# A change to a kernel

A Trainium2 kernel in Tile. Each change is traced through the code before it is run; then its result is given, and at the end why.

## The reference

~~~python
import numpy as np
import jax
import jax.numpy as jnp
def _softmax(x, axis=-1):
    return jax.nn.softmax(x, axis=axis)
def _gelu(x):
    return jax.nn.gelu(x, approximate=True)
def _silu(x):
    return jax.nn.silu(x)
def _sigmoid(x):
    return jax.nn.sigmoid(x)
def _layernorm(x, axis=-1, eps=1e-05):
    m = jnp.mean(x, axis=axis, keepdims=True)
    v = jnp.var(x, axis=axis, keepdims=True)
    return (x - m) / jnp.sqrt(v + eps)
def _scatter_add(tgt, idx, src, axis=0):
    return tgt.at[idx].add(src)
def _segment_sum(src, seg, n):
    return jax.ops.segment_sum(src, seg, n)
kernel_name = 'mk_gnn_resnorm_d2_gnn_r16_6e7d3a'
def setup_inputs(seed: int=0):
    np.random.seed(seed)
    _w = jnp.asarray
    def _rec_inputs():
        import jax
        import jax.numpy as jnp
        _gk = jax.random.key(seed)
        x = -0.0006008 + 1.001 * jax.random.normal(jax.random.fold_in(_gk, 1), (6250, 256), jnp.float32)
        src = jax.random.randint(jax.random.fold_in(_gk, 2), (100000,), 0, 6250, jnp.int32)
        dst = jnp.minimum((6250 * jax.random.uniform(jax.random.fold_in(_gk, 3), (100000,)) ** 2.0).astype(jnp.int32), 99999)
        _o = jnp.argsort(dst, stable=True)
        src = src[_o]
        dst = dst[_o]
        edge_attr_64 = -9.77346e-05 + 0.999888 * jax.random.normal(jax.random.fold_in(_gk, 12), (100000, 64), jnp.float32)
        return (x, src, dst, edge_attr_64)
    x, src, dst, edge_attr_64 = _rec_inputs()
    def _L0_gnn_setup():
        import jax, jax.numpy as jnp
        import numpy as np
        N_NODES = 625
        N_EDGES = 20000
        D = 256
        key = jax.random.key(seed)
        k1, k2, k3, k4, k5 = jax.random.split(key, 5)
        x = jax.random.normal(k1, (N_NODES, D), dtype=jnp.float32)
        src = jax.random.randint(k2, (N_EDGES,), 0, N_NODES, dtype=jnp.int32)
        dst = jax.random.randint(k3, (N_EDGES,), 0, N_NODES, dtype=jnp.int32)
        s = 1.0 / np.sqrt(D)
        theta_w = jax.random.uniform(k4, (D, D), jnp.float32, -s, s)
        theta_b = jnp.zeros((D,), jnp.float32)
        phi_w = jax.random.uniform(k5, (D, D), jnp.float32, -s, s)
        phi_b = jnp.zeros((D,), jnp.float32)
        return {'x': x, 'src': src, 'dst': dst, 'theta_w': theta_w, 'theta_b': theta_b, 'phi_w': phi_w, 'phi_b': phi_b}
    _L0_gnn_all = _L0_gnn_setup()
    _L0_gnn_in = {k: v for k, v in _L0_gnn_all.items() if k in ('theta_w', 'theta_b', 'phi_w', 'phi_b')}
    del _L0_gnn_all
    def _L1_gnn_setup():
        import jax, jax.numpy as jnp
        import numpy as np
        N_NODES = 3125
        N_EDGES = 50000
        FEAT = 256
        EDIM = 64
        OUT = 256
        key = jax.random.key(seed)
        ks = jax.random.split(key, 12)
        s_in = 1.0 / np.sqrt(FEAT)
        s_u = 1.0 / np.sqrt(OUT + EDIM)
        s_ro = 1.0 / np.sqrt(OUT)
        return {'x': jax.random.normal(ks[0], (N_NODES, FEAT), jnp.float32), 'he': jax.random.normal(ks[1], (N_EDGES, EDIM), jnp.float32), 'src': jax.random.randint(ks[2], (N_EDGES,), 0, N_NODES, jnp.int32), 'dst': jax.random.randint(ks[3], (N_EDGES,), 0, N_NODES, jnp.int32), 'W_in': jax.random.normal(ks[4], (FEAT, OUT), jnp.float32) * s_in, 'b_in': jnp.zeros((OUT,), jnp.float32), 'W_u0': jax.random.normal(ks[5], (OUT + EDIM, OUT), jnp.float32) * s_u, 'b_u0': jnp.zeros((OUT,), jnp.float32), 'W_u1': jax.random.normal(ks[6], (OUT + EDIM, OUT), jnp.float32) * s_u, 'b_u1': jnp.zeros((OUT,), jnp.float32), 'W_ro': jax.random.normal(ks[7], (OUT, OUT), jnp.float32) * s_ro, 'b_ro': jnp.zeros((OUT,), jnp.float32)}
    _L1_gnn_all = _L1_gnn_setup()
    _L1_gnn_in = {k: v for k, v in _L1_gnn_all.items() if k in ('W_in', 'b_in', 'W_u0', 'b_u0', 'W_u1', 'b_u1', 'W_ro', 'b_ro')}
    del _L1_gnn_all
    return {'x': x, 'src': src, 'dst': dst, 'edge_attr_64': edge_attr_64, 'L0_gnn_theta_w': _L0_gnn_in['theta_w'], 'L0_gnn_theta_b': _L0_gnn_in['theta_b'], 'L0_gnn_phi_w': _L0_gnn_in['phi_w'], 'L0_gnn_phi_b': _L0_gnn_in['phi_b'], 'L1_gnn_W_in': _L1_gnn_in['W_in'], 'L1_gnn_b_in': _L1_gnn_in['b_in'], 'L1_gnn_W_u0': _L1_gnn_in['W_u0'], 'L1_gnn_b_u0': _L1_gnn_in['b_u0'], 'L1_gnn_W_u1': _L1_gnn_in['W_u1'], 'L1_gnn_b_u1': _L1_gnn_in['b_u1'], 'L1_gnn_W_ro': _L1_gnn_in['W_ro'], 'L1_gnn_b_ro': _L1_gnn_in['b_ro']}
def reference(x, src, dst, edge_attr_64, L0_gnn_theta_w, L0_gnn_theta_b, L0_gnn_phi_w, L0_gnn_phi_b, L1_gnn_W_in, L1_gnn_b_in, L1_gnn_W_u0, L1_gnn_b_u0, L1_gnn_W_u1, L1_gnn_b_u1, L1_gnn_W_ro, L1_gnn_b_ro):
    import jax
    import jax.numpy as jnp
    def _L0_gnn_ref(x, src, dst, theta_w, theta_b, phi_w, phi_b):
        import jax, jax.numpy as jnp
        import numpy as np
        N_NODES = 625
        N_EDGES = 20000
        D = 256
        x_src = x[src]
        x_dst = x[dst]
        theta_x = (x_dst - x_src) @ theta_w.T + theta_b
        phi_x = x_src @ phi_w.T + phi_b
        e = jax.nn.relu(theta_x + phi_x)
        out = jax.ops.segment_max(e, dst, num_segments=x.shape[0])
        return jnp.where(jnp.isfinite(out), out, 0.0)
    def _L1_gnn_ref(x, he, src, dst, W_in, b_in, W_u0, b_u0, W_u1, b_u1, W_ro, b_ro):
        import jax, jax.numpy as jnp
        import numpy as np
        N_NODES = 3125
        N_EDGES = 50000
        FEAT = 256
        EDIM = 64
        OUT = 256
        n = x.shape[0]
        hv = x @ W_in + b_in
        deg = jax.ops.segment_sum(jnp.ones_like(dst, jnp.float32), dst, num_segments=n)
        has_in = (deg > 0)[:, None]
        for W, b in ((W_u0, b_u0), (W_u1, b_u1)):
            m = jnp.concatenate([hv[src], he], axis=-1)
            m = jax.nn.relu(m @ W + b)
            msg = jax.ops.segment_max(m, dst, num_segments=n)
            hv = jnp.where(has_in, msg + hv, hv)
        return jax.nn.relu(hv @ W_ro + b_ro)
    x = _layernorm(x + _L0_gnn_ref(x, src, dst, L0_gnn_theta_w, L0_gnn_theta_b, L0_gnn_phi_w, L0_gnn_phi_b), axis=-1)
    x = _layernorm(x + _L1_gnn_ref(x, edge_attr_64, src, dst, L1_gnn_W_in, L1_gnn_b_in, L1_gnn_W_u0, L1_gnn_b_u0, L1_gnn_W_u1, L1_gnn_b_u1, L1_gnn_W_ro, L1_gnn_b_ro), axis=-1)
    return x
_drawn_inputs = setup_inputs
def setup_inputs(seed=0):
    import zlib
    import numpy as np
    out = dict(_drawn_inputs(seed))
    spreads = {'L0_gnn_theta_b': (0.0, 0.1),
     'L0_gnn_phi_b': (0.0, 0.1),
     'L1_gnn_b_in': (0.0, 0.1),
     'L1_gnn_b_u0': (0.0, 0.1),
     'L1_gnn_b_u1': (0.0, 0.338),
     'L1_gnn_b_ro': (0.0, 0.315)}
    factors = {}
    for name, (base, spread) in spreads.items():
        noise = np.random.default_rng([zlib.crc32(name.encode()), seed]).standard_normal(out[name].shape)
        drawn = base * np.exp(spread * noise) if base else spread * noise
        out[name] = jnp.asarray(drawn.astype(out[name].dtype))
    for name, factor in factors.items():
        out[name] = (out[name] * factor).astype(out[name].dtype)
    return out
~~~

## The kernel

This version passes the check below. Parts that the changes do not touch are left out, as marked.

~~~python
from contextlib import ExitStack
import concourse.bass as bass
import concourse.tile as tile
from concourse import mybir
from concourse._compat import with_exitstack
from concourse.ap import dram_disjoint_views
F32 = mybir.dt.float32
BF16 = mybir.dt.bfloat16
I32 = mybir.dt.int32
AF = mybir.ActivationFunctionType
OP = mybir.AluOpType
AX = mybir.AxisListType
PSUM = bass.MemoryType.PSUM
DRAM = bass.MemoryType.DRAM
P = 128
N = 6250
D = 256
DE = 64
E = 100000
NT = 49
K = 8
GE = P * K
NG = -(-E // GE)
EP = NG * GE
STEPS = EP // P
W = DE + 2
# ... lines 27 to 40 stand in the diff
        return max(b for b in range(NB) if P * FIRST[b] <= max(p, 0))
    return near(P * t, -SLACK), near(P * (t + 1), SLACK)
SPAN = [span(t) for t in range(NT)]
@with_exitstack
def any_order(
    ctx: ExitStack, tc: tile.TileContext, x, xT, src, dst, he, th_wT, th_b, ph_wT, ph_b,
    w_in, b_in, w_u0, b_u0, w_u1, b_u1, w_ro, b_ro, out,
):
    nc = tc.nc
    const = ctx.enter_context(tc.tile_pool(name="any_const", bufs=1))
    dram = ctx.enter_context(tc.tile_pool(name="any_dram", bufs=1, space=DRAM))
    psum = ctx.enter_context(tc.tile_pool(name="any_psum", bufs=2, space=PSUM))
    jmp = const.tile([P, P], I32)
    nc.gpsimd.iota(jmp, pattern=[[1, P]], base=0, channel_multiplier=-1)
    ident = const.tile([P, P], F32)
    nc.vector.tensor_scalar(ident, jmp, 0.0, None, OP.is_equal)
    below = const.tile([P, P], F32)
    nc.vector.tensor_scalar(below, jmp, 0.0, None, OP.is_lt)
    above = const.tile([P, P], F32)
    nc.vector.tensor_scalar(above, jmp, 0.0, None, OP.is_gt)
    part_i = const.tile([P, 1], I32)
    nc.gpsimd.iota(part_i, pattern=[[0, 1]], base=0, channel_multiplier=1)
    part = const.tile([P, 1], F32)
    nc.vector.tensor_copy(part, part_i)
    col_i = const.tile([P, P], I32)
    nc.gpsimd.iota(col_i, pattern=[[1, P]], base=0, channel_multiplier=0)
    col = const.tile([P, P], BF16)
    nc.vector.tensor_copy(col, col_i)
    ones = const.tile([P, NT], F32)
    nc.vector.memset(ones, 1.0)
    eps = const.tile([P, 1], F32)
    nc.vector.memset(eps, EPS)
    low = const.tile([P, D], F32)
    nc.vector.memset(low, -BIG)
    rows = nc.dram_tensor("any_rows", [EP, W], F32, kind="Internal").ap()
    ways = dram_disjoint_views(rows, K)
    S = dram.tile([EP, D], F32, name="S_any")
    table = [dram.tile([N, D], F32, name=f"any_table{r}") for r in range(3)]
# ... lines 79 to 81 left out
    has = const.tile([P, NT], F32)
    end_i = const.tile([P, NT], I32)
    car_i = const.tile([P, NT], I32)
    lim = const.tile([P, STEPS], F32)
    lim2 = const.tile([P, P], F32)
    order = const.tile([P, STEPS, 2], I32)
    def height(t):
        return min(P, N - t * P)
    def broadcast(v, name):
        t = const.tile([P, D], F32, name=name)
        nc.scalar.dma_start(t, v.partition_broadcast(P))
        return t
    def weight(w, name):
        t = const.tile([P, 2, D], F32, name=name)
        nc.scalar.dma_start(t, w.rearrange("(k p) f -> p k f", p=P))
        return t
    tb = broadcast(th_b, "tb")
    pb = broadcast(ph_b, "pb")
    nc.vector.tensor_add(tb, tb, pb)
    bin_sb = broadcast(b_in, "bin_sb")
    bu = [broadcast(b_u0, "bu0"), broadcast(b_u1, "bu1")]
    bro = broadcast(b_ro, "bro")
    win_sb = weight(w_in, "win_sb")
    wu = [weight(w_u0[:D, :], "wu0"), weight(w_u1[:D, :], "wu1")]
    wro_sb = weight(w_ro, "wro_sb")
    thph = const.tile([P, 2, 2, D], F32)
    nc.scalar.dma_start(thph[:, :, 1, :], th_wT.rearrange("(k p) f -> p k f", p=P))
    nc.scalar.dma_start(thph[:, :, 0, :], ph_wT.rearrange("(k p) f -> p k f", p=P))
    nc.vector.tensor_sub(thph[:, :, 0, :], thph[:, :, 0, :], thph[:, :, 1, :])
    whe = []
    for r, w in enumerate((w_u0, w_u1)):
        t = const.tile([P, 2, D], F32, name=f"whe{r}")
        nc.vector.memset(t, 0.0)
        for s in range(2):
            nc.scalar.dma_start(t[s * DE:(s + 1) * DE, s, :], w[D:, :])
        whe.append(t)
    with tc.tile_pool(name="any_sort1", bufs=1) as one, tc.tile_pool(name="any_sort", bufs=2) as pool:
        full = NG - 1
        rest = (E - full * GE) // K
        d_i = one.tile([P, NG, K], I32)
        s_i = one.tile([P, NG, K], I32)
        nc.vector.memset(d_i[:, full, :], PAD)
        nc.vector.memset(s_i[:, full, :], 0)
        for t, a in ((d_i, dst), (s_i, src)):
            nc.sync.dma_start(t[:, :full, :], a[:full * GE].rearrange("(g p j) -> p g j", p=P, j=K))
            nc.sync.dma_start(t[:rest, full, :], a[full * GE:].rearrange("(p j) -> p j", j=K))
        d_f = one.tile([P, NG * K], F32)
        nc.vector.tensor_copy(d_f, d_i.rearrange("p g j -> p (g j)"))
        bits = one.tile([P, NG * K], I32)
        lo = one.tile([P, NG * K], BF16)
        hi = one.tile([P, NG * K], BF16)
        nc.vector.tensor_scalar(bits, d_i.rearrange("p g j -> p (g j)"), P - 1, None, OP.bitwise_and)
        nc.vector.tensor_copy(lo, bits)
        nc.vector.tensor_scalar(bits, d_i.rearrange("p g j -> p (g j)"), 7, None, OP.arith_shift_right)
        nc.vector.tensor_copy(hi, bits)
        def one_hot(g):
            cut = slice(g * K, (g + 1) * K)
            ol = pool.tile([P, K, P], BF16, name="ol")
            nc.vector.tensor_tensor(ol, col.unsqueeze(1).to_broadcast([P, K, P]),
                                    lo[:, cut].unsqueeze(2).to_broadcast([P, K, P]), OP.is_equal)
            oh = pool.tile([P, K, NT], BF16, name="oh")
            nc.vector.tensor_tensor(oh, col[:, :NT].unsqueeze(1).to_broadcast([P, K, NT]),
                                    hi[:, cut].unsqueeze(2).to_broadcast([P, K, NT]), OP.is_equal)
            return ol, oh
        hist = psum.tile([P, 512], F32, tag="a", name="hist")
        for g in range(NG):
            ol, oh = one_hot(g)
            for j in range(K):
                nc.tensor.matmul(hist[:, :NT], ol[:, j, :], oh[:, j, :], start=(g == 0 and j == 0),
                                 stop=(g == NG - 1 and j == K - 1))
        cnt = one.tile([P, NT], F32)
        nc.vector.tensor_copy(cnt, hist[:, :NT])
        nc.vector.tensor_scalar(has, cnt, 0.0, None, OP.is_gt)
        incl = one.tile([P, NT], F32)
        nc.vector.tensor_tensor_scan(incl, ones, cnt, 0.0, OP.mult, OP.add)
        before = psum.tile([P, 512], F32, tag="a", name="before")
# ... lines 158 to 167 left out
        quot_i = one.tile([P, NT], I32)
        nc.vector.tensor_scalar(quot_i, end, 1.0 / STEPS, None, OP.mult)
# ... lines 170 to 173 left out
        nc.vector.scalar_tensor_tensor(over, owner, float(STEPS), end, OP.mult, OP.subtract)
# ... lines 175 to 186 left out
        for g in range(NG):
# ... lines 188 to 192 left out
            line = pool.tile([P, K, W], F32, name="line", bufs=4)
# ... lines 194 to 199 left out
            ol, oh = one_hot(g)
# ... lines 201 to 226 left out
            pos = pool.tile([P, K], I32, name="pos", bufs=4)
# ... lines 228 to 234 left out
        keep = one.tile([P, STEPS], F32)
# ... lines 236 to 250 left out
    node = ctx.enter_context(tc.tile_pool(name="any_node", bufs=1))
    x_sb = node.tile([P, NT, D], F32)
    h_sb = node.tile([P, NT, D], F32)
    early = ctx.enter_context(tc.tile_pool(name="any_early", bufs=1))
    for t in range(NT):
# ... lines 256 to 259 left out
        ps = psum.tile([P, 512], F32, tag="c", name="ps0", bufs=4)
# ... lines 261 to 267 left out
    work = ctx.enter_context(tc.tile_pool(name="any_work", bufs=2))
    def edges(r):
# ... lines 270 to 272 left out
        for c in range(STEPS // K):
            run = work.tile([P, K, D], F32, name="run", bufs=2)
            for j in range(K):
                s = c * K + j
                nc.gpsimd.indirect_dma_start(
                    out=run[:, j, :], out_offset=None, in_=table[r],
                    in_offset=bass.IndirectOffsetOnAxis(ap=order[:, s, 0:1], axis=0))
            if r > 0:
                hr = work.tile([P, K, DE], F32, name="hr", bufs=3)
                nc.scalar.dma_start(hr, R_v[:, c * K:(c + 1) * K, :DE])
                hp = psum.tile([P, 512], F32, tag="a", name="hp")
                for q in range(K // 2):
                    nc.tensor.transpose(hp[:, q * P:(q + 1) * P], hr[:, 2 * q:2 * q + 2, :].rearrange("p s f -> p (s f)"), ident)
                hT = work.tile([P, K // 2, P], F32, name="hT")
                nc.scalar.copy(hT.rearrange("p q e -> p (q e)"), hp)
                for q in range(K // 2):
                    ps = psum.tile([P, 512], F32, tag="c", name="psh", bufs=4)
                    nc.tensor.matmul(ps, hT[:, q, :], whe[r - 1].rearrange("p s f -> p (s f)"),
                                     start=True, stop=True)
                    two = run[:, 2 * q:2 * q + 2, :].rearrange("p s f -> p (s f)")
                    nc.vector.tensor_add(two, two, ps)
            for j in range(K):
                s = c * K + j
                if s:
                    nc.vector.scalar_tensor_tensor(run[:, j, :], prev, lim[:, s:s + 1], run[:, j, :],
# ... lines 298 to 300 left out
        lp = psum.tile([P, 512], F32, tag="b", name="lp")
        for k in range(2):
            nc.tensor.transpose(lp[:, k * P:(k + 1) * P], prev[:, k * P:(k + 1) * P], ident)
        cT = work.tile([P, 2, P], F32, name="cT")
        for k in range(2):
            nc.vector.tensor_tensor_scan(cT[:, k, :], lim2, lp[:, k * P:(k + 1) * P], -BIG, OP.min, OP.max)
        cp = psum.tile([P, 512], F32, tag="b", name="cp")
        for k in range(2):
            nc.tensor.transpose(cp[:, k * P:(k + 1) * P], cT[:, k, :], ident)
        cs = work.tile([P, D], F32, name="cs")
        nc.vector.tensor_copy(cs, cp[:, :D])
        nc.sync.dma_start(carry[r][:P, :], cs)
    def best(r, t, n):
        m = work.tile([P, D], F32, name="m", bufs=3)
        nc.gpsimd.indirect_dma_start(out=m[:n], out_offset=None, in_=S,
                                     in_offset=bass.IndirectOffsetOnAxis(ap=end_i[:n, t:t + 1], axis=0))
        v = work.tile([P, D], F32, name="v", bufs=3)
# ... lines 318 to 321 left out
    def norm(dest, a, n):
        st = work.tile([P, nc.vector.BN_STATS_DIM], F32, name="st")
        nc.vector.bn_stats(st[:n], a)
        mv = work.tile([P, nc.vector.BN_AGGR_DIM], F32, name="mv")
        nc.vector.bn_aggr(mv[:n], st[:n])
        sd = work.tile([P, 1], F32, name="sd")
        nc.scalar.activation(sd[:n], mv[:n, 1:2], AF.Sqrt, bias=eps[:n])
        rs = work.tile([P, 1], F32, name="rs")
        nc.vector.reciprocal(rs[:n], sd[:n])
        nc.vector.tensor_scalar(dest, a, mv[:n, 0:1], rs[:n], OP.subtract, OP.mult)
    def project(a, n, w):
        tp = psum.tile([P, 512], F32, tag="b", name="tp")
        for k in range(2):
            nc.tensor.transpose(tp[:, k * P:k * P + n], a[:, k * P:(k + 1) * P], ident[:n, :n])
        aT = work.tile([P, 2, P], F32, name="aT", bufs=3)
        nc.scalar.copy(aT[:, :, :n], tp[:, :2 * P].rearrange("p (k e) -> p k e", k=2)[:, :, :n])
        ps = psum.tile([P, 512], F32, tag="c", name="psp", bufs=4)
        for k in range(2):
            nc.tensor.matmul(ps[:n, :D], aT[:, k, :n], w[:, k, :], start=(k == 0), stop=(k == 1))
        return ps[:n, :D]
    def to_table(r, t, n):
        ps = project(h_sb[:n, t, :], n, wu[r - 1])
        g1 = work.tile([P, D], F32, name="g", bufs=3)
        nc.vector.tensor_add(g1[:n], ps, bu[r - 1][:n])
        nc.scalar.dma_start(table[r][t * P:t * P + n, :], g1[:n])
    edges(0)
    for t in range(NT):
        n = height(t)
        m = best(0, t, n)
        nc.vector.tensor_add(m[:n], m[:n], h_sb[:n, t, :])
        nc.vector.tensor_scalar(m[:n], m[:n], 0.0, has[:n, t:t + 1], OP.max, OP.mult)
        nc.vector.tensor_add(m[:n], m[:n], x_sb[:n, t, :])
        norm(x_sb[:n, t, :], m[:n], n)
        ps = project(x_sb[:n, t, :], n, win_sb)
        nc.vector.tensor_add(h_sb[:n, t, :], ps, bin_sb[:n])
        to_table(1, t, n)
    for r in (1, 2):
        edges(r)
        for t in range(NT):
            n = height(t)
            m = best(r, t, n)
            nc.vector.tensor_scalar(m[:n], m[:n], 0.0, has[:n, t:t + 1], OP.max, OP.mult)
            nc.vector.tensor_add(h_sb[:n, t, :], h_sb[:n, t, :], m[:n])
            if r == 1:
                to_table(2, t, n)
            else:
                ps = project(h_sb[:n, t, :], n, wro_sb)
                o = work.tile([P, D], F32, name="g", bufs=3)
                nc.vector.tensor_add(o[:n], ps, bro[:n])
                nc.vector.scalar_tensor_tensor(o[:n], o[:n], 0.0, x_sb[:n, t, :], OP.max, OP.add)
                y = work.tile([P, D], F32, name="y")
                norm(y[:n], o[:n], n)
                nc.sync.dma_start(out[t * P:t * P + n, :], y[:n])
@with_exitstack
def gnn_kernel(
    ctx: ExitStack, tc: tile.TileContext, x, xT, src, dst, he, th_wT, th_b, ph_wT, ph_b,
    w_in, b_in, w_u0, b_u0, w_u1, b_u1, w_ro, b_ro, pos, heT, xTn, xn, w_inT, out,
):
    nc = tc.nc
    const = ctx.enter_context(tc.tile_pool(name="const", bufs=1))
    dram = ctx.enter_context(tc.tile_pool(name="dram", bufs=1, space=DRAM))
    table = [dram.tile([ROWS, D], F32, name=f"table{r}") for r in range(3)]
    jmp = const.tile([P, P], I32)
    nc.gpsimd.iota(jmp, pattern=[[1, P]], base=0, channel_multiplier=-1)
    ident = const.tile([P, P], F32)
    nc.vector.tensor_scalar(ident, jmp, 0.0, None, OP.is_equal)
    above = const.tile([P, P], F32)
    nc.vector.tensor_scalar(above, jmp, 0.0, None, OP.is_gt)
    every = const.tile([P, P], F32)
    nc.vector.memset(every, 1.0)
    col_i = const.tile([P, P], I32)
    nc.gpsimd.iota(col_i, pattern=[[1, P]], base=0, channel_multiplier=0)
    col = const.tile([P, P], BF16)
    nc.vector.tensor_copy(col, col_i)
    col_f = const.tile([P, P], F32)
    nc.vector.tensor_copy(col_f, col_i)
    floor = const.tile([1, NB], F32)
    nc.vector.memset(floor, 0.0)
    ceil = const.tile([1, NB], F32)
    nc.vector.memset(ceil, float(PAD))
    for b in range(1, NB):
        done = [t for t in range(NT) if SPAN[t][1] < b]
        ahead = [t for t in range(NT) if SPAN[t][0] >= b]
        if done:
            nc.vector.memset(floor[:, b:b + 1], float(P * (done[-1] + 1)))
        if ahead:
# ... lines 408 to 439 stand in the diff
            out_of = pro.tile([1, 2, NB], F32, name="out_of", bufs=1)
            nc.vector.tensor_tensor(out_of[:, 0, :], fd[0:1, :], floor, OP.is_lt)
            nc.vector.tensor_tensor(out_of[:, 1, :], fd[0:1, :], ceil, OP.is_gt)
            bad = pro.tile([1, 1], F32, name="bad", bufs=1)
            nc.vector.tensor_reduce(bad, out_of.rearrange("p a b -> p (a b)"), AX.X, OP.max)
            nc.vector.tensor_max(downs[0:1, :], downs[0:1, :], bad)
# ... lines 446 to 452 stand in the diff
                "p (b s) -> p b s", s=BLOCKS[0]), AX.X, OP.min)
# ... lines 454 to 465 stand in the diff
                w = min(2, PART - i)
                ps = pps.tile([P, 512], F32, name="ps0")
                for q in range(w):
                    for k in range(2):
# ... lines 470 to 479 stand in the diff
        any_order(tc, x, xT, src, dst, he, th_wT, th_b, ph_wT, ph_b, w_in, b_in, w_u0, b_u0, w_u1, b_u1,
                  w_ro, b_ro, out)
    with cmp.Else():
        in_order(tc, locals())
@with_exitstack
def in_order(ctx: ExitStack, tc: tile.TileContext, g):
    nc = tc.nc
    table, ident, above, every, col, col_f = (g[n] for n in ("table", "ident", "above", "every", "col", "col_f"))
    whole, lim, lo, hi, s_s, fd, pd, ld, nd = (g[n] for n in ("whole", "lim", "lo", "hi", "s_s", "fd", "pd", "ld", "nd"))
    heT, xTn, xn, out = (g[n] for n in ("heT", "xTn", "xn", "out"))
    ctx.enter_context(tc.manual_schedule())
# ... lines 491 to 497 stand in the diff
    end_i = one.tile([P, NT], I32, name="end_i")
    eps = one.tile([P, 1], F32, name="eps")
    nc.vector.memset(eps, EPS)
    ones = one.tile([P, NT], F32, name="ones")
    nc.vector.memset(ones, 1.0)
    def weight(w, name):
        t = one.tile([P, 2, D], F32, name=name)
        nc.scalar.dma_start(t, w.rearrange("(k p) f -> p k f", p=P))
        return t
    def line(v, name):
        t = one.tile([1, D], F32, name=name)
        nc.scalar.dma_start(t, v.rearrange("(o f) -> o f", o=1))
        return t
    th = weight(g["th_wT"], "th")
    tb, pb = line(g["th_b"], "tb"), line(g["ph_b"], "pb")
    wcat = one.tile([P, 2, 2 * D], F32, name="wcat")
# ... lines 514 to 524 stand in the diff
    bro = line(g["b_ro"], "bro")
    whe = []
    for r, w in enumerate((g["w_u0"], g["w_u1"])):
        t = one.tile([P, 2, D], F32, name=f"whe{r}")
        nc.vector.memset(t, 0.0)
        for s in range(2):
            nc.scalar.dma_start(t[s * DE:(s + 1) * DE, s, :], w[D:, :])
        whe.append(t)
    link = one.tile([P, NB], F32, name="link")
    nc.vector.tensor_scalar(link, whole, 2.0 * BIG, -BIG, OP.mult, OP.add)
# ... lines 535 to 537 left out
    nid = one.tile([P, NB], F32, name="nid")
    def lanes():
        goes = one.tile([P, NB], F32, name="goes")
        nc.vector.tensor_tensor(goes, ld, nd, OP.is_equal)
        nc.vector.tensor_mul(goes, goes, whole)
        nc.vector.tensor_scalar(goes, goes, -1.0, 1.0, OP.mult, OP.add)
        cross = one.tile([P, NB], F32, name="cross")
        nc.vector.tensor_tensor(cross, fd, pd, OP.is_equal)
        nc.vector.tensor_mul(goes, goes, cross)
        nc.vector.scalar_tensor_tensor(nid, fd, 1.0, goes, OP.add, OP.mult)
        nc.vector.tensor_scalar(nid, nid, -1.0, None, OP.add)
    def fuse(i):
        ps = psum.tile([P, 512], F32, tag="pr", name="fuse_p")
        for k in range(2):
# ... lines 552 to 574 stand in the diff
        nc.vector.tensor_copy(cnt, hist[:, :NT])
        ps = psum.tile([P, 512], F32, tag="pr", name="sums")
        nc.tensor.matmul(ps[:, :NT], above, cnt, start=True, stop=True)
        nc.tensor.matmul(ps[:, 64:64 + NT], every, cnt, start=True, stop=True)
        sums.append(ps)
        nc.vector.tensor_scalar(has, cnt, 0.0, None, OP.is_gt)
    def ends_b():
        lower, total = sums[0][:, :NT], sums[0][:, 64:64 + NT]
        nc.vector.tensor_tensor_scan(incl, ones, total, 0.0, OP.mult, OP.add)
# ... lines 584 to 588 left out
    def stats(a, name):
        st = work.tile([P, nc.vector.BN_STATS_DIM], F32, name="st")
        nc.vector.bn_stats(st, a)
        mv = work.tile([P, nc.vector.BN_AGGR_DIM], F32, name="mv", bufs=4)
        nc.vector.bn_aggr(mv, st)
        sd = work.tile([P, 1], F32, name="sd", bufs=4)
        nc.scalar.activation(sd, mv[:, 1:2], AF.Sqrt, bias=eps)
        return mv, sd
    def norm(dest, a, mv, sd):
        nc.vector.reciprocal(sd, sd)
        nc.vector.tensor_scalar(dest, a, mv[:, 0:1], sd, OP.subtract, OP.mult)
    def turned(a):
        tp = psum.tile([P, 512], F32, tag="tp", name="tp")
        for k in range(2):
            nc.tensor.transpose(tp[:, k * P:(k + 1) * P], a[:, k * P:(k + 1) * P], ident)
        aT = work.tile([P, 2, P], F32, name="aT")
        nc.scalar.copy(aT.rearrange("p k e -> p (k e)"), tp[:, :2 * P])
        return aT
# ... lines 607 to 614 stand in the diff
        def at(slot, f, *a):
            tasks.setdefault(slot, []).append((f, a))
        S_w, S_r = S[r]
        carried_in = []
        pending = []
        def sources(s):
            if s % K == 0:
                runs[s // K] = work.tile([P, K, D], F32, name="run", bufs=4)
            nc.gpsimd.indirect_dma_start(
# ... lines 624 to 630 stand in the diff
            hp[i] = psum.tile([P, 512], F32, tag="he", name="hp", bufs=3)
            if r > 0:
                nc.tensor.matmul(hp[i], hT[c][:, q, :], whe[r - 1].rearrange("p s f -> p (s f)"), start=True, stop=False)
            nc.tensor.matmul(hp[i], ident, runs[c][:, 2 * q:2 * q + 2, :].rearrange("p s f -> p (s f)"),
                             start=(r == 0), stop=True)
        def over_lanes(b, last):
            lp = psum.tile([P, 512], F32, tag="tp", name="lp")
            nc.tensor.transpose(lp[:, 2 * P:3 * P], link[:, b:b + 1].to_broadcast([P, P]), ident)
            lim2 = work.tile([P, P], F32, name="lim2")
            nc.scalar.copy(lim2, lp[:, 2 * P:3 * P])
            for k in range(2):
                nc.tensor.transpose(lp[:, k * P:(k + 1) * P], last[:, k * P:(k + 1) * P], ident)
            to, of = cT[b % 2], cT[(b + 1) % 2]
            def scan():
                for k in range(2):
                    nc.vector.tensor_tensor_scan(to[:, k, 1:], lim2, lp[:, k * P:(k + 1) * P],
                                                 of[:, k, P:] if b else 0.0, OP.min, OP.max)
                if b:
                    nc.scalar.copy(to[:, :, 0:1], of[:, :, P:])
                else:
                    nc.vector.memset(to[:, :, 0:1], 0.0)
            def back():
                cp = psum.tile([P, 512], F32, tag="tp", name="cp")
                for k in range(2):
                    nc.tensor.transpose(cp[:, k * P:(k + 1) * P], to[:, k, :P], ident)
                carried_in.append(b)
                nc.scalar.copy(cs[:, b % KEPT, :D], cp[:, :D])
            at(FIRST[b] + BLOCKS[b], scan)
            at(FIRST[b] + BLOCKS[b] + 1, back)
        def node(t, g, b):
# ... lines 661 to 663 left out
            def rows():
                o["m"] = work.tile([P, D], F32, name="m", bufs=7)
                i = nc.gpsimd.indirect_dma_start(
                    out=o["m"], out_offset=None, in_=S_r[:P * (FIRST[SPAN[t][1]] + BLOCKS[SPAN[t][1]]), :],
                    in_offset=bass.IndirectOffsetOnAxis(ap=end_i[:, t:t + 1], axis=0))
                for w in pending:
                    tc.add_manual_dep(i.ins, w.ins.name, mybir.DependencyInfo(
                        mybir.DependencyClass.Sync, mybir.DependencyReason.DATA), reason="rows of S")
                pending.clear()
            def picks():
                o["pick"] = []
                for blk in range(SPAN[t][0], SPAN[t][1] + 1):
                    p = work.tile([P, P], F32, name="pick", bufs=4)
                    nc.vector.tensor_scalar(p, col_f, nid[:, blk:blk + 1], float(-P * t), OP.subtract, OP.is_equal)
                    o["pick"].append((blk, p))
            def carried():
                assert max(carried_in) - SPAN[t][0] < KEPT
                o["v"] = psum.tile([P, 512], F32, tag="v", name="v", bufs=1)
# ... lines 682 to 698 stand in the diff
            def first_d():
                o["mv"] = stats(o["m"], "m")
            def first_e():
# ... lines 702 to 713 stand in the diff
            def next_b():
                nc.vector.tensor_add(h_sb[:, t, :], h_sb[:, t, :], o["m"])
                o["aT"] = turned(h_sb[:, t, :])
            def next_c():
                o["ps"] = times(o["aT"], wu1 if r == 1 else wro, bu1 if r == 1 else bro, D)
# ... lines 719 to 746 stand in the diff
            at(8, lanes)
            for i in range(2):
                at(10 + i, fuse, i)
            at(12, fuse_b)
            for i in range(NT // PART):
                at(14 + 8 * i, lambda i=i: nc.sync.dma_start(x_sb[:, i * PART:(i + 1) * PART, :],
                                                             xn[:, i * PART:(i + 1) * PART, :]))
            for c in range(NG):
                at(3 * c + 4, count, c)
            begin = 3 * NG + 6
            at(begin - 2, ends_a)
            at(begin - 1, ends_b)
        gap = (4, 4, 6)[r]
# ... lines 760 to 772 stand in the diff
            c, j = divmod(s, K)
            if r > 0:
                if s == 0:
                    for i in range(4):
                        features(i)
                elif j == 0 and c + 3 < NG:
# ... lines 779 to 785 stand in the diff
            if s > FIRST[blk]:
                nc.vector.scalar_tensor_tensor(cur, prev, lim[:, s:s + 1], row, OP.min, OP.max)
# ... lines 788 to 797 stand in the diff
            for f, a in tasks.pop(s, ()):
                f(*a)
        while tasks:
            for f, a in tasks.pop(min(tasks)):
                f(*a)
    for r in range(3):
        sweep(r)
def kernel(x, src, dst, edge_attr_64, L0_gnn_theta_w, L0_gnn_theta_b, L0_gnn_phi_w, L0_gnn_phi_b,
           L1_gnn_W_in, L1_gnn_b_in, L1_gnn_W_u0, L1_gnn_b_u0, L1_gnn_W_u1, L1_gnn_b_u1,
           L1_gnn_W_ro, L1_gnn_b_ro):
    import numpy as np
    import concourse.bacc as bacc
# ... lines 810 to 816 stand in the diff
    d, p, s = laid(dst, PAD), laid(dst, PAD, -1), laid(src, 0)
    flat = np.concatenate([b.reshape(-1) for b in d])
    nxt = np.concatenate([flat[1:], np.full(1, -1, flat.dtype)])
    edge = [np.stack([b[:, 0] for b in d], 1), np.stack([b[:, 0] for b in p], 1), np.stack([b[:, -1] for b in d], 1),
# ... lines 821 to 827 stand in the diff
        ("theta_wT", np.asarray(L0_gnn_theta_w).T), ("theta_b", L0_gnn_theta_b),
        ("phi_wT", np.asarray(L0_gnn_phi_w).T), ("phi_b", L0_gnn_phi_b),
        ("W_in", L1_gnn_W_in), ("b_in", L1_gnn_b_in), ("W_u0", L1_gnn_W_u0), ("b_u0", L1_gnn_b_u0),
        ("W_u1", L1_gnn_W_u1), ("b_u1", L1_gnn_b_u1), ("W_ro", L1_gnn_W_ro), ("b_ro", L1_gnn_b_ro),
        ("pos", pos), ("heT", heT), ("xTn", xn.T.reshape(2, P, ROWS).transpose(1, 0, 2)),
        ("xn", xn.reshape(NT, P, D).transpose(1, 0, 2)), ("W_inT", np.asarray(L1_gnn_W_in).T),
    ]
    nc = bacc.Bacc("TRN2", target_bir_lowering=False, num_devices=1)
    arrays, args = {}, []
    for name, a in given:
        a = np.ascontiguousarray(a)
        arrays[f"in_{name}"] = a
        args.append(nc.dram_tensor(f"in_{name}", a.shape, mybir.dt.from_np(a.dtype), kind="ExternalInput").ap())
    args.append(nc.dram_tensor("out", (N, D), F32, kind="ExternalOutput").ap())
# ... lines 842 to 845 left out
~~~

## The check

Each version is built for the chip and then run in the instruction-level simulator with its race detector on. The run must end, and the outputs must be finite and agree with the reference within bounds. A version can fail by a data race, a semaphore race, a deadlock, NaN or inf, wrong values, a read of memory that it has not written, or a refusal by the build. The simulator fills memory that was never written with NaN and refuses most reads of bytes that still belong to an earlier tile. Tile gives a tile its slot at its first write; tiles of one tag take their slots in the order in which the code first writes them, while other ready work may be reordered; a deadlock over slots is found when the kernel is built.

## Change 1, to the kernel above

~~~diff
--- before.py
+++ after.py
@@ -27,14 +27,16 @@
 PAD = P * NT - 1
 BIG = 1.7e38
 EPS = 1e-5
-BLOCKS = [56] * 12 + [48, 32, 16, 16]
+BLOCKS = [56] * 12 + [48, 32, 16, 8, 6]
 NB = len(BLOCKS)
+FS = sum(BLOCKS)
+FE = P * FS
 FIRST = [sum(BLOCKS[:b]) for b in range(NB)]
 PART = 7
 ROWS = P * NT
 AHEAD = 2 * K
 KEPT = 7
-SLACK = 950
+SLACK = 600
 def span(t):
     def near(n, off):
         p = E * (min(n, N) / N) ** 0.5 + off
@@ -408,32 +410,32 @@
             nc.vector.memset(ceil[:, b:b + 1], float(P * ahead[0] - 1))
     ends_sb = const.tile([P, 4, NB], I32)
     fd, pd, ld, nd = (ends_sb[:, i, :] for i in range(4))
-    s_s = const.tile([P, STEPS], I32)
+    s_s = const.tile([P, FS], I32)
     whole = const.tile([P, NB], F32)
-    lim = const.tile([P, STEPS], F32)
+    lim = const.tile([P, FS], F32)
     breaks = const.tile([P, 1], I32)
-    lo = const.tile([P, STEPS], BF16)
-    hi = const.tile([P, STEPS], BF16)
+    lo = const.tile([P, FS], F32)
+    hi = const.tile([P, FS], BF16)
     with tc.manual_schedule(), tc.tile_pool(name="pro", bufs=2) as pro, \
             tc.tile_pool(name="pro_ps", bufs=4, space=PSUM) as pps:
         wd = pro.tile([P, 2, D], F32, name="wd", bufs=1)
         wt = pro.tile([P, 2, D], F32, name="wt", bufs=1)
-        nc.scalar.dma_start(wd, ph_wT.rearrange("(k p) f -> p k f", p=P))
+        nc.sync.dma_start(wd, ph_wT.rearrange("(k p) f -> p k f", p=P))
         nc.scalar.dma_start(wt, th_wT.rearrange("(k p) f -> p k f", p=P))
-        dp = pro.tile([P, 2 * STEPS], I32, name="dp", bufs=1)
-        d_s, p_s = dp[:, :STEPS], dp[:, STEPS:]
+        dp = pro.tile([P, 2 * FS], I32, name="dp", bufs=1)
+        d_s, p_s = dp[:, :FS], dp[:, FS:]
         parts = []
         for g in range(NT // PART):
             xg = pro.tile([P, 2, PART * P], F32, name="xg", bufs=NT // PART)
             nc.sync.dma_start(xg, xTn[:, :, g * PART * P:(g + 1) * PART * P])
             parts.append(xg)
             if g == 0:
-                nc.sync.dma_start(dp, pos[:, 4 * NB:4 * NB + 2 * STEPS])
+                nc.sync.dma_start(dp, pos[:, 4 * NB:4 * NB + 2 * FS])
                 nc.sync.dma_start(ends_sb.rearrange("p a b -> p (a b)"), pos[:, :4 * NB])
-        nc.sync.dma_start(s_s, pos[:, 4 * NB + 2 * STEPS:])
+        nc.sync.dma_start(s_s, pos[:, 4 * NB + 2 * FS:])
         nc.vector.tensor_sub(wd, wd, wt)
         def check():
-            down = pro.tile([P, STEPS], F32, name="down", bufs=1)
+            down = pro.tile([P, FS], F32, name="down", bufs=1)
             nc.vector.tensor_tensor(down, p_s, d_s, OP.is_gt)
             downs = pro.tile([P, 1], F32, name="downs", bufs=1)
             nc.vector.tensor_reduce(downs, down, AX.X, OP.max)
@@ -446,7 +448,7 @@
             breaks_p = pps.tile([P, 512], F32, name="breaks_p", bufs=1)
             nc.tensor.matmul(breaks_p[:, :1], every, downs, start=True, stop=True)
             nc.vector.tensor_copy(breaks, breaks_p[:, :1])
-            keep = pro.tile([P, STEPS], F32, name="down", bufs=1)
+            keep = pro.tile([P, FS], F32, name="down", bufs=1)
             nc.vector.tensor_tensor(keep, p_s, d_s, OP.is_equal)
             alike = BLOCKS.count(BLOCKS[0])
             nc.vector.tensor_reduce(whole[:, :alike], keep[:, :alike * BLOCKS[0]].rearrange(
@@ -454,12 +456,11 @@
             for b in range(alike, NB):
                 nc.vector.tensor_reduce(whole[:, b:b + 1], keep[:, FIRST[b]:FIRST[b] + BLOCKS[b]], AX.X, OP.min)
             nc.vector.tensor_scalar(lim, keep, 2.0 * BIG, -BIG, OP.mult, OP.add)
-            bits = pro.tile([P, STEPS], I32, name="bits", bufs=1)
+            bits = pro.tile([P, FS], I32, name="bits", bufs=1)
             nc.vector.tensor_scalar(bits, d_s, P - 1, None, OP.bitwise_and)
-            nc.vector.tensor_copy(lo, bits)
+            nc.vector.tensor_scalar(lo, bits, -1.0, None, OP.mult)
             nc.vector.tensor_scalar(bits, d_s, 7, None, OP.arith_shift_right)
             nc.vector.tensor_copy(hi, bits)
-        turn = 0
         for g, xg in enumerate(parts):
             g0 = pro.tile([P, PART, D], F32, name="g0", bufs=3)
             for i in range(0, PART, 2):
@@ -470,10 +471,9 @@
                         nc.tensor.matmul(ps[:, q * D:(q + 1) * D], xg[:, k, (i + q) * P:(i + q + 1) * P], wd[:, k, :],
                                          start=(k == 0), stop=(k == 1))
                 put = g0[:, i:i + w, :].rearrange("p a f -> p (a f)")
-                (nc.scalar.copy if turn % 2 else nc.vector.tensor_copy)(put, ps[:, :w * D])
-                turn += 1
+                nc.scalar.copy(put, ps[:, :w * D])
             nc.sync.dma_start(table[0][g * PART * P:(g + 1) * PART * P, :].rearrange("(a p) f -> p a f", p=P), g0)
-            if g == 2:
+            if g == 0:
                 check()
     bad = nc.values_load(breaks[0:1, 0:1], min_val=0, max_val=P)
     with tc.If(bad > 0) as cmp:
@@ -491,7 +491,7 @@
     one = ctx.enter_context(tc.tile_pool(name="one", bufs=1))
     work = ctx.enter_context(tc.tile_pool(name="work", bufs=2))
     psum = ctx.enter_context(tc.tile_pool(name="psum", bufs=2, space=PSUM))
-    S = [dram_disjoint_views(nc.dram_tensor(f"S{r}", [EP, D], F32, kind="Internal").ap(), 2) for r in range(3)]
+    S = [dram_disjoint_views(nc.dram_tensor(f"S{r}", [FE, D], F32, kind="Internal").ap(), 2) for r in range(3)]
     x_sb = one.tile([P, NT, D], F32, name="x_sb")
     h_sb = one.tile([P, NT, D], F32, name="h_sb")
     has = one.tile([P, NT], F32, name="has")
@@ -514,11 +514,9 @@
     nc.scalar.dma_start(wcat[:, :, :D], g["w_in"].rearrange("(k p) f -> p k f", p=P))
     winT = weight(g["w_inT"], "winT")
     wu0 = weight(g["w_u0"][:D, :], "wu0")
-    bcat = one.tile([1, 2 * D], F32, name="bcat")
-    nc.scalar.dma_start(bcat[:, :D], g["b_in"].rearrange("(o f) -> o f", o=1))
     binT = one.tile([P, 2], F32, name="binT")
     nc.scalar.dma_start(binT, g["b_in"].rearrange("(k p) -> p k", p=P))
-    bu0 = line(g["b_u0"], "bu0")
+    b2 = line(g["b_u0"], "b2")
     wu1 = weight(g["w_u1"][:D, :], "wu1")
     bu1 = line(g["b_u1"], "bu1")
     wro = weight(g["w_ro"], "wro")
@@ -552,23 +550,32 @@
             nc.tensor.matmul(ps[:, :D], winT[:, k, i * P:(i + 1) * P], wu0[:, k, :], start=(k == 0), stop=(k == 1))
         nc.scalar.copy(wcat[:, i, D:], ps[:, :D])
     def fuse_b():
-        ps = psum.tile([P, 512], F32, tag="pr", name="fuse_p")
-        for k in range(2):
-            nc.tensor.matmul(ps[:1, :D], binT[:, k:k + 1], wu0[:, k, :], start=(k == 0), stop=(k == 1))
-        nc.vector.tensor_add(bcat[:, D:], ps[:1, :D], bu0)
+        for b, w in ((b2, wu0), (bu1, wu1), (bro, wro)):
+            ps = psum.tile([P, 512], F32, tag="pr", name="fuse_p")
+            for k in range(2):
+                nc.tensor.matmul(ps[:1, :D], binT[:, k:k + 1], w[:, k, :], start=(k == 0), stop=(k == 1))
+            nc.vector.tensor_add(b, b, ps[:1, :D])
         nc.vector.tensor_add(tb, tb, pb)
     hist = psum.tile([P, 512], F32, tag="v", name="hist", bufs=1)
+    none = one.tile([P, NT], BF16, name="none")
+    nc.vector.memset(none, 0.0)
     def count(c):
-        cut = slice(c * K, (c + 1) * K)
-        ol = work.tile([P, K, P], BF16, name="ol", bufs=1)
-        nc.vector.tensor_tensor(ol, col.unsqueeze(1).to_broadcast([P, K, P]),
-                                lo[:, cut].unsqueeze(2).to_broadcast([P, K, P]), OP.is_equal)
+        k = min(K, FS - c * K)
+        b = max(i for i in range(NB) if FIRST[i] <= c * K)
+        tiles = [t for t in range(NT) if SPAN[t][0] <= b <= SPAN[t][1]]
+        t0, w = tiles[0], len(tiles)
+        off = work.tile([P, K, P], BF16, tag="pt", name="off", bufs=4)
+        for j in range(k):
+            nc.scalar.activation(off[:, j, :], col_f, AF.Abs, bias=lo[:, c * K + j:c * K + j + 1])
+        ol = work.tile([P, K, P], BF16, tag="pt", name="ol", bufs=4)
+        nc.scalar.activation(ol[:, :k, :], off[:, :k, :], AF.Relu, scale=-1.0, bias=every[:, 0:1])
         oh = work.tile([P, K, NT], BF16, name="oh", bufs=1)
-        nc.vector.tensor_tensor(oh, col[:, :NT].unsqueeze(1).to_broadcast([P, K, NT]),
-                                hi[:, cut].unsqueeze(2).to_broadcast([P, K, NT]), OP.is_equal)
-        for j in range(K):
-            nc.tensor.matmul(hist[:, :NT], ol[:, j, :], oh[:, j, :], start=(c == 0 and j == 0),
-                             stop=(c == NG - 1 and j == K - 1))
+        nc.vector.tensor_tensor(oh[:, :k, :w], col[:, t0:t0 + w].unsqueeze(1).to_broadcast([P, k, w]),
+                                hi[:, c * K:c * K + k].unsqueeze(2).to_broadcast([P, k, w]), OP.is_equal)
+        if c == 0:
+            nc.tensor.matmul(hist[:, :NT], ol[:, 0, :], none, start=True, stop=False)
+        for j in range(k):
+            nc.tensor.matmul(hist[:, t0:t0 + w], ol[:, j, :], oh[:, j, :w], start=False, stop=(c == NG - 1 and j == k - 1))
     cnt, incl, end = (one.tile([P, NT], F32, name=n) for n in ("cnt", "incl", "end"))
     sums = []
     def ends_a():
@@ -607,8 +614,9 @@
     def times(aT, w, b, n, tag="pr"):
         ps = psum.tile([P, 512], F32, tag=tag, name="prod", bufs=3 if tag == "he" else 2)
         for k in range(2):
-            nc.tensor.matmul(ps[:, :n], aT[:, k, :], w[:, k, :], start=(k == 0), stop=False)
-        nc.tensor.matmul(ps[:, :n], every[0:1, :], b, start=False, stop=True)
+            nc.tensor.matmul(ps[:, :n], aT[:, k, :], w[:, k, :], start=(k == 0), stop=(k == 1 and b is None))
+        if b is not None:
+            nc.tensor.matmul(ps[:, :n], every[0:1, :], b, start=False, stop=True)
         return ps
     def sweep(r):
         tasks = {}
@@ -624,7 +632,7 @@
                 out=runs[s // K][:, s % K, :], out_offset=None, in_=table[r],
                 in_offset=bass.IndirectOffsetOnAxis(ap=s_s[:, s:s + 1], axis=0))
         def features(c):
-            hT[c] = work.tile([P, K // 2, P], F32, name="hT", bufs=4)
+            hT[c] = work.tile([P, K // 2, P], F32, tag="pt", name="hT", bufs=4)
             nc.scalar.dma_start(hT[c].rearrange("p q e -> p (q e)"), heT[c])
         def pair(i):
             c, q = divmod(i, K // 2)
@@ -682,17 +690,19 @@
                 for blk, p in o["pick"]:
                     nc.tensor.matmul(o["v"][:, :N1], p, cs[:, blk % KEPT, :N1], start=(blk == SPAN[t][0]),
                                      stop=(blk == SPAN[t][1]))
-                if r == 0:
-                    o["h"] = times(o["xT"], th, tb, D, tag="he")
             def x_in():
                 o["xT"] = work.tile([P, 2, P], F32, name="xT", bufs=3)
                 nc.sync.dma_start(o["xT"], xTn[:, :, t * P:(t + 1) * P])
+            def theta():
+                o["h"] = times(o["xT"], th, tb, D, tag="he")
+            def theta_out():
+                nc.scalar.copy(h_sb[:, t, :], o["h"][:, :D])
             def first_a():
                 no = work.tile([P, 1], F32, name="no")
                 nc.vector.tensor_scalar(no, o["v"][:, D:D + 1], -1.0, BIG, OP.add, OP.mult)
                 nc.vector.scalar_tensor_tensor(o["m"], o["v"][:, :D], no, o["m"], OP.add, OP.max)
             def first_b():
-                nc.vector.tensor_add(o["m"], o["m"], o["h"][:, :D])
+                nc.vector.tensor_add(o["m"], o["m"], h_sb[:, t, :])
                 nc.scalar.activation(o["m"], o["m"], AF.Relu, scale=has[:, t:t + 1])
             def first_c():
                 nc.vector.tensor_add(o["m"], o["m"], x_sb[:, t, :])
@@ -702,12 +712,15 @@
                 norm(x_sb[:, t, :], o["m"], *o["mv"])
                 o["aT"] = turned(x_sb[:, t, :])
             def first_f():
-                o["ps"] = times(o["aT"], wcat, bcat, 2 * D)
+                o["g"] = times(o["aT"], wcat[:, :, D:], b2, D)
             def first_g():
+                o["ps"] = times(o["aT"], wcat[:, :, :D], None, D)
+            def first_h():
                 new = work.tile([P, D], F32, name="new", bufs=3)
-                nc.scalar.copy(new, o["ps"][:, D:])
+                nc.scalar.copy(new, o["g"][:, :D])
+                nc.scalar.dma_start(table[1][t * P:(t + 1) * P, :], new)
+            def first_i():
                 nc.scalar.copy(h_sb[:, t, :], o["ps"][:, :D])
-                nc.sync.dma_start(table[1][t * P:(t + 1) * P, :], new)
             def next_a():
                 nc.vector.tensor_max(o["m"], o["m"], o["v"][:, :D])
                 nc.scalar.activation(o["m"], o["m"], AF.Relu, scale=has[:, t:t + 1])
@@ -719,28 +732,31 @@
             def next_d():
                 new = work.tile([P, D], F32, name="new", bufs=3)
                 nc.scalar.copy(new, o["ps"][:, :D])
-                nc.sync.dma_start(table[2][t * P:(t + 1) * P, :], new)
+                nc.scalar.dma_start(table[2][t * P:(t + 1) * P, :], new)
             def last_d():
                 nc.vector.scalar_tensor_tensor(o["m"], o["ps"][:, :D], 0.0, x_sb[:, t, :], OP.max, OP.add)
             def last_e():
                 o["mv"] = stats(o["m"], "m")
             def last_f():
-                y = work.tile([P, D], F32, name="new", bufs=3)
-                norm(y, o["m"], *o["mv"])
-                nc.sync.dma_start(out[t * P:t * P + n, :], y[:n])
+                o["y"] = work.tile([P, D], F32, name="new", bufs=3)
+                norm(o["y"], o["m"], *o["mv"])
+            def last_g():
+                nc.scalar.dma_start(out[t * P:t * P + n, :], o["y"][:n])
             at(g, rows)
             if r == 0:
-                at(b - 12, x_in)
+                at(8 * t + 8, x_in)
+                at(8 * t + 20, theta)
+                at(8 * t + 21, theta_out)
             at(b - 3, picks)
             at(b - 2, carried)
             if r == 0:
                 for i, f in ((0, first_a), (1, first_b), (3, first_c), (4, first_d), (6, first_e), (7, first_f),
-                             (9, first_g)):
+                             (8, first_g), (9, first_h), (10, first_i)):
                     at(b + i, f)
             else:
                 for i, f in ((0, next_a), (2, next_b), (3, next_c)):
                     at(b + i, f)
-                for i, f in ((5, next_d),) if r == 1 else ((5, last_d), (6, last_e), (8, last_f)):
+                for i, f in ((5, next_d),) if r == 1 else ((5, last_d), (6, last_e), (8, last_f), (9, last_g)):
                     at(b + i, f)
         begin = 0
         if r == 0:
@@ -760,13 +776,13 @@
         b = 0
         for t in range(NT):
             e = max(FIRST[SPAN[t][1]] + BLOCKS[SPAN[t][1]], begin)
-            b = max(b + (gap if b < STEPS else 3), e + 4, min(e + AHEAD + 4, STEPS + 4))
+            b = max(b + (gap if b < FS else 3), e + 4, min(e + AHEAD + 4, FS + 4))
             node(t, max(e, b - AHEAD - 4), b)
         runs, hT, hp = {}, {}, {}
         prev = None
         blk = 0
-        for s in range(-AHEAD, STEPS):
-            if s + AHEAD < STEPS:
+        for s in range(-AHEAD, FS):
+            if s + AHEAD < FS:
                 sources(s + AHEAD)
             if s < 0:
                 continue
@@ -779,7 +795,7 @@
                     features(c + 3)
             if s == 0:
                 pair(0)
-            if s % 2 == 0 and s + 2 < STEPS:
+            if s % 2 == 0 and s + 2 < FS:
                 pair(s // 2 + 1)
             cur = runs[c][:, j, :]
             row = hp[s // 2][:, (s % 2) * D:(s % 2 + 1) * D]
@@ -788,10 +804,11 @@
             else:
                 nc.vector.tensor_copy(cur, row)
             prev = cur
-            if j == K - 1:
-                size = BLOCKS[blk]
-                to = S_w[P * FIRST[blk]:P * (FIRST[blk] + size), :].rearrange("(p s) f -> p s f", p=P)
-                pending.append(nc.sync.dma_start(to[:, s - FIRST[blk] - j:s - FIRST[blk] + 1, :], runs.pop(c)))
+            if j == K - 1 or s in (FS - 3, FS - 1):
+                k = 2 if s == FS - 1 else j + 1
+                to = S_w[P * FIRST[blk]:P * (FIRST[blk] + BLOCKS[blk]), :].rearrange("(p s) f -> p s f", p=P)
+                at_ = s + 1 - k - FIRST[blk]
+                pending.append(nc.sync.dma_start(to[:, at_:at_ + k, :], runs[c][:, j + 1 - k:j + 1, :]))
             if s == FIRST[blk] + BLOCKS[blk] - 1:
                 over_lanes(blk, prev)
                 blk += 1
@@ -810,7 +827,7 @@
     from concourse.bass_utils import run_bass_kernel_spmd
     def laid(a, pad, first=None):
         a = np.asarray(a)
-        a = np.concatenate([a, np.full((EP - E,) + a.shape[1:], pad, a.dtype)])
+        a = np.concatenate([a, np.full((FE - E,) + a.shape[1:], pad, a.dtype)])
         if first is not None:
             a = np.concatenate([np.full(1, first, a.dtype), a[:-1]])
         return [a[P * f:P * (f + n)].reshape((P, n) + a.shape[1:]) for f, n in zip(FIRST, BLOCKS)]
@@ -821,7 +838,8 @@
             np.stack([nxt[P * f:P * (f + n)].reshape(P, n)[:, -1] for f, n in zip(FIRST, BLOCKS)], 1)]
     pos = np.concatenate(edge + [np.concatenate(a, 1) for a in (d, p, s)], 1).astype(np.int32)
     heT = np.concatenate(laid(edge_attr_64, 0), 1)
-    heT = heT.reshape(P, STEPS // K, K // 2, 2 * DE).transpose(1, 3, 2, 0).reshape(STEPS // K, P, K // 2 * P)
+    heT = np.pad(heT, ((0, 0), (0, NG * K - FS), (0, 0)))
+    heT = heT.reshape(P, NG, K // 2, 2 * DE).transpose(1, 3, 2, 0).reshape(NG, P, K // 2 * P)
     xn = np.concatenate([np.asarray(x), np.zeros((ROWS - N, D), np.float32)])
     given = [
         ("x", x), ("xT", np.asarray(x).T), ("src", src), ("dst", dst), ("he", edge_attr_64),
~~~

### Trace

1. Hunks in order.
- Constants: `BLOCKS` ends 16, 8, 6; `NB`=17, `FS`=782, `FE`=100096, `SLACK`=600.
- Prologue: tiles sized `FS`; `lo` becomes F32 and negated; `wd` loads on sync; evacuation is ScalarE only; `check()` moves to `g == 0`.
- `S` has `FE` rows.
- `bcat` and `bu0` go; `b2` comes; `fuse_b` folds `b_in` into `b2`, `bu1`, `bro`.
- `count`: one-hot by Abs/Relu in tag "pt" (4 slots), windowed `oh`, zeroing matmul with `none` into `hist`.
- `times` accepts `b=None`; `hT` joins "pt".
- `theta`/`theta_out` run early, through tag "he" into `h_sb`.
- `first_f`..`first_i` split over tag "pr"; table and output stores move to scalar; `last_g` is new.
- Loops run to `FS`; tail stores of `S`; `runs.pop` is gone.
- Host pads to `FE`, and `heT` to `NG*K`=784.

2. Layout. `FIRST`: 0, 56, ..., 616, 672, 720, 752, 768, 776; the end is 782. All starts are multiples of 8, so no chunk straddles a block. `FE - E` = 96 pad edges. Pairs: `s + 2 < FS` last holds at s=778, giving pair 390 for steps 780 and 781; pair 391 is never built, so unwritten `runs[97][:, 6:8]` stays unread. `features(97)` loads the zero-padded `heT[97]`.

3. Tail stores. s=775: k=8, at_=776-8-768=0, block 15 rows 0..7. s=779 (j=3): k=4, at_=0, `runs[97][:, 0:4]`. s=781 (j=5): k=2, at_=4, `[:, 4:6]`. Block 16's six columns are each written once, and both stores join `pending`. The gathers of tiles ending in block 16 sit at g ≥ 782, after them.

4. Is the windowed histogram complete? `check` tests only `fd[0:1, :]`, the first node of each block, against `floor` and `ceil`. With sorted `dst`, `fd` ≥ floor excludes tiles whose span ended before b. `fd[b+1]` ≤ `P*ahead[0]-1` keeps tiles with `SPAN[t][0] >= b+1` out of block b. So on the in-order path every edge lies in the window. The last block holds pad node 6271, `hi`=48, and `SPAN[48][1]`=16 since p=100600 ≥ 99328. If the slack of 600 is exceeded, `any_order` runs, which uses its own `STEPS` and `EP` and is untouched. The spread of an edge position is at most about 158, so 600 is near four deviations.

5. PSUM bits in `hist`. The matmul on `none` with `start=True` writes zeros on 128 partitions, columns 0..48. The Trainium skill, "PSUM — Partial Sum Buffer", says such a matmul clears the bank's bits and sets those it writes, and later matmuls without the flag add. Every window `t0:t0+w` lies inside 0..48, so all add onto zero. `none` is memset before use. `stop` comes at c=97, j=5, on a window only; the same page gives that flag no observable effect. Tag "v" has one slot, and the first `carried` is at b-2 ≥ 302, after `ends_a` at 298.

6. One-hot values. `off` = |col − lo| ≤ 127, exact in bf16; `Relu(1 − off)` is 1 at equality, else 0. The biases are F32 `[P,1]` SBUF pointers, legal on ScalarE. The Trainium skill, "ScalarE: Activation LUTs", lists abs among the functions in every set. At c=97, k=6: `off[:, :6]` is written and only `:k` is read; `oh[:, j, :w]` likewise. `lo = bits * -1.0` converts int32 ≤ 127 to fp32, exact.

7. Tag "pt". Sizes: `off` and `ol` are 8×128×2 = 2048 bytes, `hT` 4×128×4 = 2048 bytes, all with `bufs=4`. In r=0, `off`, `ol` alternate, each released within its own `count`. The last count is at slot 295, and `features` runs only for r>0, taking four slots at s=0. `features(c+3)` reuses the slot of `hT[c-1]`, whose last pair was issued at s=8c−4. No cycle forms.

8. Bias algebra. The reference has hv = xW_in + b_in. `h_sb` now holds hv − b_in. Table 1 = x·(W_in·Wu0) + b_in·Wu0 + b_u0 = `times(..., wcat[:, :, D:], b2)`. Table 2 = h·Wu1 + (b_in·Wu1 + b_u1). Readout = h·Wro + (b_in·Wro + b_ro). All three match `fuse_b`, which runs once at slot 12. `theta` for t=0 is at slot 20, so it reads `tb` after `tb += pb`. `wcat[:, :, D:][:, k, :]` is a 256-column slice, filled by `fuse` at slots 10 and 11.

9. Does `theta_out` precede `first_b`? It sits at 8t+21. `first_b` is at b+1, with b ≥ e+4 and e ≥ 300. For t ≤ 35, 8t+21 ≤ 301 < 305. For t=36, p = 100000·√(4736/6250)+600 ≈ 87650, block 12, e=720, far above 309; t=48 gives 405. The order holds. `first_i` overwrites `h_sb[:, t]` at b+10, after the read at b+1.

10. Tag "he", three slots. In step s the order is pair, DVE read, tasks. At s=20: pair 11 is issued, pair 10 is half read, theta takes the third slot. At s=21: pair 10 is finished, `theta_out` reads theta. At s=22: pair 12 takes pair 10's slot, its reader issued already. At s=24, pair 13 follows theta's release. Three live tiles at most, each reader ahead of the next first write. The cadence 8t+20 is always even, so t=48 (404, 405) repeats this.

11. `xT`, three slots: loaded at 8t+8, last read at 8t+20. The load at 8t+24 is the third since; tile t is already consumed. Two live at most.

12. Tag "pr", two slots. Node t writes `g` at b+7, `ps` at b+8, and reads them at b+9, b+10. With gap 4 the next writes are at b+11 and b+12. With gap 3 (b ≥ 782), node t+1's `first_f` shares slot b+10 with node t's `first_i`; node t registered first, so `first_i` precedes it, and `g` was read at b+9. `first_g` of t+1 at b+11 follows the read of `ps`. Two slots suffice. `sums` is taken at 298 and read at 299, before any `first_f` (≥ 311). `aT` (two slots) lives b+6..b+8, and the next one comes at b+9 or later. `fuse_b` takes three tiles in turn, each read before the next is started.

13. Tag "new", three slots: `y` is written at b+8 and stored at b+9, with a gap of at least 3. The scalar-queue stores are plain DMAs on tracked tiles. PSUM: pr 2, tp 2, he 3, v 1 = 8 banks, unchanged. The `KEPT` assertion: the smaller slack narrows spans; tile 0 spans blocks 0..2, and at the tail tile 47 starts near p≈97510, block 14, against a maximum of 16. Early tiles run from slot 302, when blocks up to 4 are carried: 4 − 0 < 7.

14. SBUF. "pt" costs 8 KiB against 2+8 KiB before; `lo` grows by about 1.5 KiB; `bcat` frees 2 KiB. The sum shrinks. In the prologue, `check()` at g=0 reads `dp` and `ends_sb`, whose loads are issued earlier in the first loop. Lines 584 to 588 (`end_i`) and 535 to 537 are left out and are not judged.

15. Weighing. No fault follows from the printed lines. The riskiest new access is the windowed accumulation `hist[:, t0:t0 + w]` with `start=False`, closed by the `none` matmul under `if c == 0` and by the floor/ceil check. Next is theta in the third "he" slot, closed by `at(8 * t + 21, theta_out)`. Remaining risk lies in the left-out `end_i` lines and in a build refusal of a new operand. The forecast is a pass.

Verdict before the run: it passes the check (chance of passing: 75 in 100).

### Result

The version passed the check.

## Why change 1 passed

A near version produced NaN or inf:

~~~text
NonfiniteError: S0 has 7680 nan elements, 23.4375% of the runs that the gather moves
~~~

From that version to this one:

~~~diff
--- before.py
+++ after.py
@@ -805,6 +805,6 @@
                 nc.vector.tensor_copy(cur, row)
             prev = cur
-            if j == K - 1 or s >= FS - 4 and s % 2:
-                k = 2 if s > FS - 4 else j + 1
+            if j == K - 1 or s in (FS - 3, FS - 1):
+                k = 2 if s == FS - 1 else j + 1
                 to = S_w[P * FIRST[blk]:P * (FIRST[blk] + BLOCKS[blk]), :].rearrange("(p s) f -> p s f", p=P)
                 at_ = s + 1 - k - FIRST[blk]
~~~

The edit that the near version broke was the tail store of `S`. `FS` is 782 and block 16 starts at step 776 with 6 steps, so chunk 97 never reaches `j == K - 1`. The added condition alone writes that block.

The passing lines `s in (FS - 3, FS - 1)` and `k = 2 if s == FS - 1 else j + 1` give k=4, `at_`=0 at s=779 and k=2, `at_`=4 at s=781. Columns 0..5 are each stored once.

The near version also fires at 779 and 781, but `k = 2 if s > FS - 4` is true at 779 as well. That store has k=2 and `at_`=2, so columns 0 and 1 of block 16 are never written: 256 rows of `S0`. The simulator fills them with NaN.

The message fits: 7680 elements are 30 rows of 256, and 30 of 128 rows is 23.4375%. The only printed gather that reads `S_r` is `rows()`, and its slice of `S_r` reaches those rows only for a tile whose span ends in block 16; the message names no tile.

The rule comes from the code: every row that `end_i` can select must be stored before the gather. On a chip those rows would hold stale bytes (not run).

The trace in hindsight. Step 3 decided it, with k and `at_` right at s=775, 779 and 781. Step 11 is false in "The load at 8t+24 is the third since": it is the second since, for tile t+2; the third since is tile t+3's load at 8t+32. In step 14, "`bcat` frees 2 KiB" stands as the net figure, since `b2` replaces `bu0` at equal size. Step 13's "Early tiles run from slot 302" is false: for tile 0, e is 300 and `min(e + AHEAD + 4, FS + 4)` makes b 320, so `rows` runs at slot 300 and `carried` at 318. Block 5 is not carried until slot 337, so 4 − 0 < 7 still holds, and the bounds 302, 305 and 311 in steps 5, 9 and 12 are true but loose. Step 14 left the lines that compute `end_i` unjudged, since they are not printed. The result settles both doubts of step 15 in the simulator: `end_i` and the build's acceptance of the new operands.

To carry over. When the step count stops being a multiple of the chunk size and special tail stores replace the regular one, run each firing step by hand with its `k` and offset, and confirm that the stored columns cover the last block with no gap.
